# A change to a kernel

A Trainium2 kernel in raw Bass. Each change is traced through the code before it is run; then its result is given, and at the end why.

## The inputs

From the reference program:

~~~python
kernel_name = 'mk_conv_preact_d2_conv_nhwc256_f8c1e7'
~~~

The reference program's inputs, by name, type and shape:

~~~text
x: float32 [1, 128, 256, 256]
L0_conv_ln_w: float32 [128, 256, 256]
L0_conv_ln_b: float32 [128, 256, 256]
L0_conv_wq: float32 [256, 128]
L0_conv_wk: float32 [256, 128]
L0_conv_wv: float32 [256, 128]
L0_conv_wb: float32 [4, 128]
L0_conv_wg_w: float32 [256, 128]
L0_conv_wg_b: float32 [256]
L0_conv_wrep_w: float32 [128, 256]
L0_conv_wrep_b: float32 [128]
L1_conv_nonbatched_bias: float32 [1, 8, 256, 256]
L1_conv_Wq: float32 [256, 256]
L1_conv_Wk: float32 [256, 256]
L1_conv_Wv: float32 [256, 256]
L1_conv_Wg: float32 [256, 256]
L1_conv_gating_bias: float32 [256]
L1_conv_Wo: float32 [256, 256]
L1_conv_bo: float32 [256]
~~~

## The kernel

This version passes the check below. Parts that the changes do not touch are left out, as marked.

~~~python
from contextlib import ExitStack
import concourse.bass as bass
from concourse import mybir
ALU = mybir.AluOpType
# ... lines 5 to 10 stand in the diff
GROUPS = 32
EPS_NORM = 1e-5
def wait(eng, sem, value):
    if isinstance(value, int) and value <= 0:
        return
    eng.wait_ge(sem, value)
def each_row(eng, rows, blk, row):
    n = rows // blk
    row(-1, blk - 1, False, False, True)
    for k in range(blk):
# ... lines 21 to 27 left out
def two_layers(nc, x, ln_w, ln_b, wq0, wk0, wv0, wg0, wb0, wg0_b, wrep, wrep_b,
               pair_bias1, wq1, wk1, wv1, wg1, wg1_b, wo1, bo1, ident, out):
    C, H, W = x.shape
    JT = W // P
    NH0 = wb0.shape[1]
    D0 = wq0.shape[1] // NH0
    NH1 = pair_bias1.shape[0]
    D1 = wq1.shape[1] // NH1
    D = W
    MT = wq0.shape[1] // P
    GS = W // GROUPS
    COUNT = float(C * H * GS)
    SCALE0 = float(D0) ** -0.5
    SCALE1 = float(D1) ** -0.5
    QR = 4
    CH = QR * W
    NCH = H // QR
    PR = 2
    PW = PR * W
    NP = H // PR
    NR1 = C
    BW = 32
    with ExitStack() as ctx:
        def sb(name, shape, dt=F32):
            return ctx.enter_context(nc.sbuf_tensor(name, shape, dt))
        def sem(name):
            return ctx.enter_context(nc.semaphore(name))
        ps = ctx.enter_context(nc.psum_tensor("ps", [P, 8, BANK], F32))
# ... lines 56 to 62 stand in the diff
        wq0_sb, wk0_sb, wv0_sb, wg0_sb = (sb(n, [P, MT * P]) for n in ("wq0_sb", "wk0_sb", "wv0_sb", "wg0_sb"))
        wb0_sb = sb("wb0_sb", [P, BW])
        wrep_sb = sb("wrep_sb", [P, MT, C])
        gb0 = sb("gb0", [P, MT])
        gb1 = sb("gb1", [P, MT])
# ... lines 68 to 73 stand in the diff
        abuf = sb("abuf", [P, 3, 2, CH])
        xa, wa, ba = (abuf[:, a] for a in range(3))
        ya, sq = (sb(n, [P, 2, CH]) for n in ("ya", "sq"))
        prod = sb("prod", [3 * BW, 2, CH])
        sum0 = sb("sum0", [P, 2, CH])
        bias_parts = nc.dram_tensor("bias_parts", [3, NH0, H, W], F32, kind="Internal").ap()
        gsum = sb("gsum", [P, 2, GROUPS])
        gtot = sb("gtot", [P, 2, GROUPS])
        st = sb("st", [P, 8, GROUPS])
        tall = sb("tall", [P, 4])
        mean_r, rstd_r = sb("mean_r", [P, PR, W]), sb("rstd_r", [P, PR, W])
        parts_sb = abuf[:].rearrange("p a n (m t k) -> p a (n m) t k", t=JT, k=W)
        x_in, w_in, b_in, xln, xres, x1 = (
# ... lines 87 to 109 stand in the diff
        a_stored = [sem("a_stored0"), sem("a_stored1")]
        st_step, st_red, st_mm = sem("st_step"), sem("st_red"), sem("st_mm")
        st_var, st_sqrt = sem("st_var"), sem("st_sqrt")
# ... lines 113 to 120 stand in the diff
        c_stored = [sem("c_stored0"), sem("c_stored1")]
        e_loaded = [sem("e_loaded0"), sem("e_loaded1")]
        e_stored = [sem("e_stored0"), sem("e_stored1")]
        def by_pair(a):
            return a.rearrange("c (p r) j -> p c (r j)", r=PR)
        def by_chunk(a):
            return a.rearrange("c (n r) j -> n c (r j)", r=QR)
        x_c, w_c, b_c = by_chunk(x), by_chunk(ln_w), by_chunk(ln_b)
        x_p, w_p, b_p, x1_p = by_pair(x), by_pair(ln_w), by_pair(ln_b), by_pair(x1_dram)
        parts_c = bias_parts.rearrange("a h (n r) j -> n a h (r j)", r=QR)
        x1_l = x1_dram.rearrange("b (t l) d -> b l t d", t=JT)
        out_l = out.rearrange("b (t l) d -> b l t d", t=JT)
        weight_loads = [
            (ident_sb[:], ident), (wq0_sb[:], wq0), (wk0_sb[:], wk0), (wv0_sb[:], wv0), (wg0_sb[:], wg0),
            (wrep_sb[:], wrep.rearrange("(t p) o -> p t o", p=P)),
            (gb0[:], wg0_b), (gb1[:], wg1_b), (rb0[:], wrep_b),
            (wq1_sb[:], wq1.rearrange("(t p) o -> p t o", p=P)),
            (wk1_sb[:], wk1.rearrange("(t p) o -> p t o", p=P)),
            (wv1_sb[:], wv1.rearrange("(t p) o -> p t o", p=P)),
            (wg1_sb[:], wg1.rearrange("(t p) o -> p t o", p=P)),
            (wo1_sb[:], wo1.rearrange("(t p) o -> p t o", p=P)),
        ]
# ... lines 143 to 150 stand in the diff
            sp.wait_ge(consts_set, 1)
            sp.dma_start(wb0_sb[:, 0:NH0], wb0).then_inc(wb0_in, 16)
            def load_chunk(n, par):
                wait(sp, a_mm, n - 1)
                sp.sem_inc(sp_seen, 1)
                wait(sp, a_sum, n * 2)
                sp.dma_start(xa[:, par], x_c[n]).then_inc(a_loaded[par], 16)
                sp.dma_start(wa[:, par], w_c[n]).then_inc(a_loaded[par], 16)
                sp.dma_start(ba[:, par], b_c[n]).then_inc(a_loaded[par], 16)
            def store_products(n, par):
                wait(sp, a_out, n + 1)
                for a in range(3):
                    sp.dma_start(parts_c[n, a], prod[a * BW:a * BW + NH0, par]).then_inc(a_stored[par], 16)
            load_chunk(0, 0)
            load_chunk(1, 1)
            for dst, src in weight_loads:
                sp.dma_start(dst, src).then_inc(weights_in, 16)
# ... lines 168 to 177 left out
            for a in range(3):
                for t in range(JT):
# ... lines 180 to 182 left out
            def load_pair(p, par):
                wait(sp, S0["res"], p - 1)
                sp.dma_start(x_in[:, par], x_p[p]).then_inc(c_loaded[par], 16)
                sp.dma_start(w_in[:, par], w_p[p]).then_inc(c_loaded[par], 16)
                sp.dma_start(b_in[:, par], b_p[p]).then_inc(c_loaded[par], 16)
            def store_pair(p, par):
                wait(sp, S0["fin"], p * 2 + 2)
# ... lines 190 to 201 left out
            def load_row(r, par):
                wait(sp, S1["res"], r - 1)
                sp.dma_start(r_in[:, par], x1_l[r]).then_inc(e_loaded[par], 16)
            def store_row(r, par):
                wait(sp, S1["fin"], r + 1)
                sp.dma_start(out_l[r], y_sb[:, par]).then_inc(e_stored[par], 16)
            for r in range(LAG):
                load_row(r, r % 2)
            with sp.Fori(LAG // 2, NR1 // 2) as i:
                for par in range(2):
                    load_row(i * 2 + par, par)
                    store_row(i * 2 + par - LAG, par)
            for r in range(NR1 - LAG, NR1):
                store_row(r, r % 2)
            for par in range(2):
                sp.wait_ge(e_stored[par], 16 * (NR1 // 2))
        @block.gpsimd
# ... lines 219 to 243 stand in the diff
                wait(pool, S0["sstep"], p * 3)
                nc.gpsimd.tensor_tensor(sqr[:], x1[:, par], x1[:, par], ALU.mult).then_inc(S0["sstep"], 1)
                nc.gpsimd.tensor_tensor(sum1[:, 0], sum1[:, 0], x1[:, par], ALU.add).then_inc(S0["sstep"], 1)
                pool.wait_ge(S0["sstep"], p * 3 + 1)
                nc.gpsimd.tensor_tensor(sum1[:, 1], sum1[:, 1], sqr[:], ALU.add).then_inc(S0["sstep"], 1)
            def residual_pair(i, par):
                p = i * 2 + par
                wait(pool, S0["fin"], p * 2 - 2)
                pool.sem_inc(S0["seen"], 1)
                nc.gpsimd.tensor_scalar(xres[:, par], x_in[:, par], 1.0, rb0[:, 0:1], ALU.mult, ALU.add
                                        ).then_inc(S0["res"], 1)
# ... lines 255 to 265 left out
            mean1 = mean_r[:, 0:1, :].to_broadcast([P, JT, D])
            rstd1 = rstd_r[:, 0:1, :].to_broadcast([P, JT, D])
            def norm_row(i, par):
                r = i * 2 + par
                pool.wait_ge(e_loaded[par], i * 16 + 16)
                wait(pool, S1["xt"], r - 1)
                nc.gpsimd.tensor_tensor(xn[:, par], r_in[:, par], mean1, ALU.subtract).then_inc(S1["nstep"], 1)
                pool.wait_ge(S1["nstep"], r + 1)
                nc.gpsimd.tensor_tensor(xn[:, par], xn[:, par], rstd1, ALU.mult).then_inc(S1["ln"], 1)
            def residual_row(r, par):
                wait(pool, S1["fin"], r - 1)
                nc.gpsimd.tensor_tensor(r_b[:, par], r_in[:, par], bo1_sb[:], ALU.add).then_inc(S1["res"], 1)
            pool.wait_ge(stats_ready[1], 1)
            norm_row(0, 0)
            norm_row(0, 1)
            residual_row(0, 0)
            with pool.Fori(1, NR1 // 2) as i:
                for par in range(2):
                    norm_row(i, par)
                    residual_row(i * 2 + par - 1, 1 - par)
            residual_row(NR1 - 1, 1)
# ... lines 287 to 292 stand in the diff
                pe.wait_ge(a_prod, n + 1)
                for half in range(CH // BANK):
                    cols = slice(half * BANK, (half + 1) * BANK)
                    for a, src in enumerate((ya, wa, ba)):
                        last = mm(psA[par][a * BW:(a + 1) * BW, half, :], wb0_sb[:], src[:, par, cols],
                                  start=True, stop=True)
                last.then_inc(a_mm, 1)
            pe.wait_ge(wb0_in, 16)
            products(0, 0, 0)
            products(1, 0, 1)
            with pe.Fori(1, NCH // 2) as i:
                for par in range(2):
                    products(i * 2 + par, i, par)
            def totals(k):
                pe.wait_ge(st_red, 2 * k + 2)
                mm(ps[:, 4, 0:2 * GROUPS], ones[:], gsum[:].rearrange("p s g -> p (s g)"),
                   start=True, stop=True).then_inc(st_mm, 1)
# ... lines 310 to 315 stand in the diff
                if h == 0:
                    pe.wait_ge(S["qe"], r + 1)
                    pe.wait_ge(S["ke"], r + 1)
# ... lines 319 to 326 stand in the diff
                wait(pe, S["pt"], g - 1)
                for t in range(JT):
                    for u in range(JT):
# ... lines 330 to 357 stand in the diff
                    if nxt and h == 0:
# ... lines 359 to 393 stand in the diff
                                      start=(m == 0), stop=(m == MT - 1))
                        last.then_inc(S0["out"], 1)
            each_row(pe, H, 4, row0)
            totals(1)
# ... lines 398 to 409 stand in the diff
                                                           xn[:, par, t, m * P:(m + 1) * P], ident_sb[:])
# ... lines 411 to 457 stand in the diff
            each_row(pe, NR1, 2, row1)
        @block.scalar
        def _(act):
            def chunk(n, i, par):
                act.wait_ge(a_loaded[par], i * 48 + 48)
                wait(act, a_sum, n * 2)
                nc.scalar.activation(sq[:, par], xa[:, par], ACT.Square).then_inc(a_sq, 1)
                act.wait_ge(a_mm, n + 1)
                wait(act, a_stored[par], i * 48)
                nc.scalar.activation(prod[:, par].rearrange("p (h n) -> p h n", n=BANK), psA[par],
                                     ACT.Copy).then_inc(a_out, 1)
            chunk(0, 0, 0)
            chunk(1, 0, 1)
            with act.Fori(1, NCH // 2) as i:
                for par in range(2):
                    chunk(i * 2 + par, i, par)
            def sqrt_of(col, n, count):
                act.wait_ge(st_var, count)
                nc.scalar.activation(st[:, col, 0:n], st[:, col - 1, 0:n], ACT.Sqrt).then_inc(st_sqrt, 1)
            sqrt_of(1, GROUPS, 1)
            sqrt_of(5, 1, 2)
            act.wait_ge(setup_done, SETUP_OPS)
            def exponentials(S, r, h, nh, par):
# ... lines 481 to 494 stand in the diff
                last.then_inc(S["ge"], 1)
            def row0(b, k, prv, cur, nxt):
                r = b * 4 + k
                par = (k + 1) % 2
                for h in range(NH0):
                    if cur:
# ... lines 501 to 514 stand in the diff
                r = b * 2 + k
                par = (k + 1) % 2
# ... lines 517 to 532 stand in the diff
            nc.vector.memset(sum0[:], 0.0).then_inc(a_sum, 2)
            def chunk(n, i, par):
                dve.wait_ge(a_loaded[par], i * 48 + 48)
                wait(dve, a_mm, n - 1)
                nc.vector.tensor_tensor(ya[:, par], xa[:, par], wa[:, par], ALU.mult).then_inc(a_prod, 1)
                dve.wait_ge(a_sum, n * 2 + 2)
                nc.vector.tensor_tensor(sum0[:, 0], sum0[:, 0], xa[:, par], ALU.add).then_inc(a_sum, 1)
                dve.wait_ge(a_sq, n + 1)
                nc.vector.tensor_tensor(sum0[:, 1], sum0[:, 1], sq[:, par], ALU.add).then_inc(a_sum, 1)
            chunk(0, 0, 0)
# ... lines 543 to 546 left out
            done = [0]
            def then(instruction):
                done[0] += 1
                instruction.then_inc(st_step, 1)
                dve.wait_ge(st_step, done[0])
            v = nc.vector
            mean, ex2, var = st[:, 6, :], st[:, 7, :], st[:, 0, :]
            def inverse_root(col, n, to):
                a, root, t = st[:, col, 0:n], st[:, col + 1, 0:n], st[:, col + 2, 0:n]
                then(v.reciprocal(to, root))
                then(v.tensor_tensor(t, to, to, ALU.mult))
                then(v.tensor_tensor(t, t, a, ALU.mult))
                then(v.tensor_scalar(t, t, -0.5, 1.5, ALU.mult, ALU.add))
                then(v.tensor_tensor(to, to, t, ALU.mult))
            def group_stats(sums, rows, k):
                for s in range(2):
                    v.tensor_reduce(gsum[:, s, :], sums[:, s, :].rearrange("p (r g e) -> p g r e", r=rows, e=GS),
                                    AX.XY, ALU.add).then_inc(st_red, 1)
                dve.wait_ge(st_mm, k + 1)
                then(v.tensor_scalar(st[:, 6:8, :], ps[:, 4, 0:2 * GROUPS].rearrange("p (s g) -> p s g", s=2),
                                     1.0 / COUNT, None, ALU.mult))
                then(v.tensor_tensor(st[:, 3, :], mean, mean, ALU.mult))
                then(v.tensor_tensor(st[:, 3, :], ex2, st[:, 3, :], ALU.subtract))
# ... lines 570 to 572 left out
            v.tensor_scalar(var, st[:, 3, :], EPS_NORM, None, ALU.add).then_inc(st_var, 1)
            dve.wait_ge(st_var, 1)
            dve.wait_ge(st_sqrt, 1)
            gr = gtot[:, 0, :]
            inverse_root(0, GROUPS, gr)
            then(v.tensor_tensor(st[:, 2, :], gr, gr, ALU.mult))
            then(v.tensor_tensor(st[:, 2, :], st[:, 2, :], st[:, 3, :], ALU.mult))
            then(v.tensor_reduce(tall[:, 0:1], st[:, 2, :], AX.X, ALU.add))
            v.tensor_scalar(st[:, 4, 0:1], tall[:, 0:1], 1.0 / GROUPS, EPS_NORM, ALU.mult, ALU.add
# ... lines 582 to 585 left out
            then(v.reciprocal(inverse_root_1, st[:, 5, 0:1]))
            then(v.tensor_tensor(tall[:, 2:3], inverse_root_1, inverse_root_1, ALU.mult))
            then(v.tensor_tensor(tall[:, 2:3], tall[:, 2:3], st[:, 4, 0:1], ALU.mult))
            then(v.tensor_scalar(tall[:, 2:3], tall[:, 2:3], -0.5, 1.5, ALU.mult, ALU.add))
            then(v.tensor_tensor(inverse_root_1, inverse_root_1, tall[:, 2:3], ALU.mult))
            then(v.tensor_scalar(gr, gr, inverse_root_1, None, ALU.mult))
            def spread(r):
                for dst, src in ((mean_r, mean), (rstd_r, gr)):
                    then(v.tensor_copy(dst[:, r, :].rearrange("p (g e) -> p g e", e=GS),
                                       src.unsqueeze(2).to_broadcast([P, GROUPS, GS])))
            for r in range(PR):
                spread(r)
            dve.wait_ge(parts_in, 16 * 3 * JT)
            parts = [parts_sb[:, a].rearrange("p h t k -> p (h t) k") for a in range(3)]
            wide = [P, NH0 * JT, W]
            then(v.tensor_tensor(parts[1], parts[1], mean_r[:, 0:1, :].to_broadcast(wide), ALU.mult))
            then(v.tensor_tensor(parts[0], parts[0], parts[1], ALU.subtract))
            then(v.tensor_tensor(parts[0], parts[0], rstd_r[:, 0:1, :].to_broadcast(wide), ALU.mult))
            flat = [parts_sb[:, a].rearrange("p h t k -> p (h t k)") for a in (0, 2)]
            v.scalar_tensor_tensor(out=nbias0[:].rearrange("p h t k -> p (h t k)"), in0=flat[0], scalar=-1.0,
                                   in1=flat[1], op0=ALU.mult, op1=ALU.subtract).then_inc(bias_ready, 1)
            dve.wait_ge(bias_ready, 1)
            v.tensor_copy(tall[:, 3:4], tall[:, 1:2]).then_inc(stats_ready[0], 1)
            dve.wait_ge(setup_done, SETUP_OPS)
            dve.wait_ge(consts_set, CONSTS)
            def bias_and_max(S, r, h, nh, par, nbias):
                dve.wait_ge(S["s"], r * nh + h + 1)
                dve.sem_inc(S["seen"], 1)
                for t in range(JT):
# ... lines 615 to 652 stand in the diff
                        dve.wait_ge(S0["out"], r)
                        if half == 0:
                            i = b - (k == 0)
                            dve.wait_ge(S0["res"], i * 2 + pair + 1)
                            wait(dve, S0["sstep"], (i * 2 + pair - 1) * 3)
                            wait(dve, c_stored[pair], i * 16)
                        v.tensor_tensor(x1[:, pair, half * W:(half + 1) * W], psJ[1][:, 0, :],
                                        xres[:, pair, half * W:(half + 1) * W], ALU.add).then_inc(S0["fin"], 1)
            each_row(dve, H, 4, row0)
            dve.wait_ge(S0["sstep"], NP * 3)
            group_stats(sum1, PR, 1)
            v.tensor_scalar(var, st[:, 3, :], EPS_NORM, None, ALU.add).then_inc(st_var, 1)
            dve.wait_ge(st_var, 3)
            dve.wait_ge(st_sqrt, 3)
            inverse_root(0, GROUPS, gr)
            spread(0)
# ... lines 669 to 692 stand in the diff
    import concourse.bacc as _bacc
    from concourse import mybir as _mybir
    from concourse.bass_utils import run_bass_kernel_spmd as _run
    def a(name):
        return _np.asarray(inputs[name])
    C, H, W = a("x").shape[1:]
    nh0 = a("L0_conv_wb").shape[0]
    hc0 = a("L0_conv_wq").shape[0]
    given = {
        "x": a("x")[0], "ln_w": a("L0_conv_ln_w"), "ln_b": a("L0_conv_ln_b"),
# ... lines 703 to 719 left out
    args.append(nc.dram_tensor("out_0_dram", (C, H, W), _mybir.dt.float32, kind="ExternalOutput").ap())
    two_layers(nc, *args)
    r = _run(nc, [arrays], core_ids=[0])
    return r.results[0]["out_0_dram"].reshape(1, C, H, W)
~~~

## The check

Each version is built for the chip and then run in the instruction-level simulator with its race detector on. The run must end, and the outputs must be finite and agree with the reference within bounds. A version can fail by a data race, a semaphore race, a deadlock, NaN or inf, wrong values, a read of memory that it has not written, or a refusal by the build. The simulator fills memory that was never written with NaN and refuses most reads of bytes that still belong to an earlier tile.

## Change 1, to the kernel above

~~~diff
--- before.py
+++ after.py
@@ -5,6 +5,7 @@
 ACT = mybir.ActivationFunctionType
 AX = mybir.AxisListType
 F32 = mybir.dt.float32
+F16 = mybir.dt.float16
 P = 128
 BANK = 512
 BIG = 3.0e38
@@ -56,7 +57,7 @@
         psS = [ps[:, b, :].rearrange("p (t k) -> p t k", t=JT) for b in (0, 1)]
         psT = [ps[:, b, :].rearrange("p (t j) -> p t j", t=JT) for b in (2, 3)]
         psJ = [ps[:, b, :].rearrange("p (t j) -> p t j", t=2) for b in (4, 5)]
-        psO = [ps[:, b, :] for b in (6, 7)]
+        psO = [ps[:, b, :].rearrange("p (m j) -> p m j", m=2) for b in (6, 7)]
         psA = [ps[0:3 * BW, b:b + 2, :] for b in (0, 2)]
         ident_sb = sb("ident_sb", [P, P])
         ones = sb("ones", [P, P])
@@ -68,6 +69,8 @@
         rb0 = sb("rb0", [P, 1])
         wq1_sb, wk1_sb, wv1_sb, wg1_sb, wo1_sb = (
             sb(n, [P, MT, D]) for n in ("wq1_sb", "wk1_sb", "wv1_sb", "wg1_sb", "wo1_sb"))
+        split0 = {n: sb(f"{n}0_parts", [P, 2, MT * P], F16) for n in "qkvg"}
+        split1 = {n: sb(f"{n}1_parts", [P, 2, MT, D], F16) for n in "qkvg"}
         bo1_sb = sb("bo1_sb", [P, JT, D])
         nbias0 = sb("nbias0", [P, NH0, JT, W])
         nbias1 = sb("nbias1", [P, NH1, JT, W])
@@ -87,23 +90,28 @@
             sb(n, [P, 2, PW]) for n in ("x_in", "w_in", "b_in", "xln", "xres", "x1"))
         sqr = sb("sqr", [P, PW])
         sum1 = sb("sum1", [P, 2, PW])
-        q_sb, k_sb, th_sb = (sb(n, [P, 2, MT, W]) for n in ("q_sb", "k_sb", "th_sb"))
-        v0_sb = sb("v0_sb", [P, 2, JT, NH0, D0 + 1])
-        v1_sb = sb("v1_sb", [P, 2, JT, NH1, D1 + 1])
+        xparts = sb("xparts", [P, 2, 2, PW], F16)
+        q_sb, k_sb = (sb(n, [P, 2, 2, MT, W], F16) for n in ("q_sb", "k_sb"))
+        th_sb = sb("th_sb", [P, 2, MT, W])
+        v_sb = sb("v_sb", [P, 2, JT, MT * P])
         p_sb = sb("p_sb", [P, 2, JT, W])
-        pT_sb = sb("pT_sb", [P, 2, JT, W])
+        pT_sb = sb("pT_sb", [P, NH1, JT, W])
         nmax = sb("nmax", [P, 2, 2 * NH1])
-        rinv = sb("rinv", [P, JT, NH1])
-        on_sb = sb("on_sb", [P, JT, MT * P])
+        rsum = sb("rsum", [P, 2, 2 * NH1])
+        rinv = sb("rinv", [P, 2 * NH1])
+        rwide = sb("rwide", [P, JT, MT * P])
+        gr_sb = sb("gr_sb", [P, MT, W])
         og_sb = sb("og_sb", [P, MT, W])
-        r_in, xn, r_b, y_sb = (sb(n, [P, 2, JT, D]) for n in ("r_in", "xn", "r_b", "y_sb"))
-        xnT = sb("xnT", [P, MT, W])
+        r_in, xn, r_b, y_sb = (buf[:, n].rearrange("p (b t d) -> p b t d", b=2, t=JT)
+                               for buf in (ya, sq) for n in range(2))
+        xnT = sb("xnT", [P, 2, MT, W], F16)
         x1_dram = nc.dram_tensor("x1_dram", [C, H, W], F32, kind="Internal").ap()
         sp_seen = sem("sp_seen")
         wb0_in = sem("wb0_in")
         weights_in = sem("weights_in")
         consts_set = sem("consts_set")
         setup_done = sem("setup_done")
+        split_step = sem("split_step")
         a_loaded = [sem("a_loaded0"), sem("a_loaded1")]
         a_prod, a_sum, a_sq = sem("a_prod"), sem("a_sum"), sem("a_sq")
         a_mm, a_out = sem("a_mm"), sem("a_out")
@@ -113,8 +121,8 @@
         parts_in, bias_ready = sem("parts_in"), sem("bias_ready")
         stats_ready = [sem("stats_ready0"), sem("stats_ready1")]
         def layer_sems(n):
-            names = ("s", "t", "av", "q", "k", "v", "g", "ot", "out", "max", "exp", "qe", "ke", "ve", "ge", "pt",
-                     "den", "on", "gate", "fin", "nstep", "ln", "sstep", "res", "xt", "xte", "seen")
+            names = ("s", "t", "av", "q", "k", "v", "g", "r", "out", "max", "exp", "qh", "qe", "kh", "ke", "ve", "ge",
+                     "pt", "den", "wide", "gr", "gate", "fin", "xh", "nstep", "ln", "sstep", "res", "xt", "xte", "seen")
             return {k: sem(f"l{n}_{k}") for k in names}
         S0, S1 = layer_sems(0), layer_sems(1)
         c_loaded = [sem("c_loaded0"), sem("c_loaded1")]
@@ -143,8 +151,8 @@
         weight_loads += [(bo1_sb[:, t, :], bo1.partition_broadcast(P)) for t in range(JT)]
         weight_loads += [(nbias1[:, h], pair_bias1[h].rearrange("(t p) k -> p t k", p=P)) for h in range(NH1)]
         WEIGHTS = 16 * len(weight_loads)
-        CONSTS = 5
-        SETUP_OPS = 3
+        CONSTS = 3
+        SETUP_OPS = 4
         block = ctx.enter_context(nc.Block())
         @block.sync
         def _(sp):
@@ -219,25 +227,41 @@
         def _(pool):
             nc.gpsimd.memset(wb0_sb[:], 0.0).then_inc(consts_set, 1)
             nc.gpsimd.memset(ones[:], 1.0).then_inc(consts_set, 1)
-            nc.gpsimd.memset(v0_sb[:], 2.0).then_inc(consts_set, 1)
-            nc.gpsimd.memset(v1_sb[:], 2.0).then_inc(consts_set, 1)
             nc.gpsimd.memset(sum1[:], 0.0).then_inc(consts_set, 1)
             pool.wait_ge(weights_in, WEIGHTS)
             nc.gpsimd.tensor_scalar(nbias1[:], nbias1[:], -1.0, 0.0, ALU.mult, ALU.add).then_inc(setup_done, 1)
             nc.gpsimd.tensor_scalar(gb0[:], gb0[:], 0.5, 0.0, ALU.mult, ALU.add).then_inc(setup_done, 1)
             nc.gpsimd.tensor_scalar(gb1[:], gb1[:], 0.5, 0.0, ALU.mult, ALU.add).then_inc(setup_done, 1)
+            nc.gpsimd.tensor_scalar(wv0_sb[:], wv0_sb[:], 0.5, 0.0, ALU.mult, ALU.add).then_inc(split_step, 1)
+            nc.gpsimd.tensor_scalar(wv1_sb[:], wv1_sb[:], 0.5, 0.0, ALU.mult, ALU.add).then_inc(split_step, 1)
+            pool.wait_ge(split_step, 2)
+            whole = [(wq0_sb, split0["q"]), (wk0_sb, split0["k"]), (wv0_sb, split0["v"]), (wg0_sb, split0["g"]),
+                     (wq1_sb, split1["q"]), (wk1_sb, split1["k"]), (wv1_sb, split1["v"]), (wg1_sb, split1["g"])]
+            for w, parts in whole:
+                nc.gpsimd.tensor_scalar(parts[:, 0], w[:], 1.0, 0.0, ALU.mult, ALU.add).then_inc(split_step, 1)
+            pool.wait_ge(split_step, 2 + len(whole))
+            for w, parts in whole:
+                last = nc.gpsimd.tensor_tensor(parts[:, 1], w[:], parts[:, 0], ALU.subtract)
+            last.then_inc(setup_done, 1)
             mean, rstd = mean_r[:].rearrange("p r j -> p (r j)"), rstd_r[:].rearrange("p r j -> p (r j)")
             def norm_pair(i, par):
                 p = i * 2 + par
                 pool.wait_ge(c_loaded[par], i * 48 + 48)
                 wait(pool, S0["g"], p * 2 - 2)
                 nc.gpsimd.tensor_tensor(xln[:, par], x_in[:, par], mean, ALU.subtract).then_inc(S0["nstep"], 1)
-                pool.wait_ge(S0["nstep"], p * 3 + 1)
+                pool.wait_ge(S0["nstep"], p * 5 + 1)
                 nc.gpsimd.tensor_tensor(xln[:, par], xln[:, par], rstd, ALU.mult).then_inc(S0["nstep"], 1)
-                pool.wait_ge(S0["nstep"], p * 3 + 2)
+                pool.wait_ge(S0["nstep"], p * 5 + 2)
                 nc.gpsimd.tensor_tensor(xln[:, par], xln[:, par], w_in[:, par], ALU.mult).then_inc(S0["nstep"], 1)
-                pool.wait_ge(S0["nstep"], p * 3 + 3)
-                nc.gpsimd.tensor_tensor(xln[:, par], xln[:, par], b_in[:, par], ALU.add).then_inc(S0["ln"], 1)
+                pool.wait_ge(S0["nstep"], p * 5 + 3)
+                nc.gpsimd.tensor_tensor(xln[:, par], xln[:, par], b_in[:, par], ALU.add).then_inc(S0["nstep"], 1)
+                pool.wait_ge(S0["nstep"], p * 5 + 4)
+                pool.sem_inc(S0["seen"], 1)
+                nc.gpsimd.tensor_scalar(xparts[:, par, 0], xln[:, par], 1.0, 0.0, ALU.mult, ALU.add
+                                        ).then_inc(S0["nstep"], 1)
+                pool.wait_ge(S0["nstep"], p * 5 + 5)
+                nc.gpsimd.tensor_tensor(xparts[:, par, 1], xln[:, par], xparts[:, par, 0], ALU.subtract
+                                        ).then_inc(S0["ln"], 1)
             def sum_pair(i, par):
                 p = i * 2 + par
                 wait(pool, S0["fin"], p * 2 + 2)
@@ -287,6 +311,7 @@
         @block.tensor
         def _(pe):
             mm = nc.tensor.matmul
+            PARTS = ((0, 0), (0, 1), (1, 0))
             def products(n, i, par):
                 wait(pe, a_out, n - 1)
                 pe.wait_ge(a_loaded[par], i * 48 + 48)
@@ -310,6 +335,7 @@
             pe.wait_ge(consts_set, CONSTS)
             totals(0)
             pe.wait_ge(weights_in, WEIGHTS)
+            pe.wait_ge(setup_done, SETUP_OPS)
             pe.wait_ge(bias_ready, 1)
             def scores(S, r, h, nh, d, par):
                 g = r * nh + h
@@ -319,8 +345,9 @@
                 wait(pe, S["exp"], g * 2 - 2)
                 m, lo = h * d // P, h * d % P
                 for t in range(JT):
-                    last = mm(psS[h % 2][:, t, :], q_sb[lo:lo + d, par, m, t * P:(t + 1) * P],
-                              k_sb[lo:lo + d, par, m, :], start=True, stop=True)
+                    for n, (a, b) in enumerate(PARTS):
+                        last = mm(psS[h % 2][:, t, :], q_sb[lo:lo + d, par, a, m, t * P:(t + 1) * P],
+                                  k_sb[lo:lo + d, par, b, m, :], start=(n == 0), stop=(n == 2))
                 last.then_inc(S["s"], 1)
             def turn_probs(S, g, h):
                 pe.wait_ge(S["exp"], g * 2 + 2)
@@ -330,28 +357,34 @@
                         last = nc.tensor.transpose(psT[h % 2][:, u, t * P:(t + 1) * P],
                                                    p_sb[:, h % 2, t, u * P:(u + 1) * P], ident_sb[:])
                 last.then_inc(S["t"], 1)
-            def weigh_values(S, r, h, nh, d, v, par):
-                g = r * nh + h
-                pe.wait_ge(S["pt"], g + 1)
-                if h == 0:
+            def weigh_values(S, r, half, nh, d, par):
+                pe.wait_ge(S["pt"], r * nh + (half + 1) * nh // 2)
+                if half == 0:
                     pe.wait_ge(S["ve"], r + 1)
-                    wait(pe, S["on"], r)
-                for t in range(JT):
-                    for u in range(JT):
-                        last = mm(psO[t][:, h * (d + 1):(h + 1) * (d + 1)], pT_sb[:, h % 2, u, t * P:(t + 1) * P],
-                                  v[:, par, u, h, :], start=(u == 0), stop=(u == JT - 1))
+                    wait(pe, S["gate"], r - 1)
+                for u in range(JT):
+                    for h in range(half * nh // 2, (half + 1) * nh // 2):
+                        m, lo = h * d // P, h * d % P
+                        last = mm(psO[par][lo:lo + d, m, :], v_sb[:, par, u, h * d:(h + 1) * d], pT_sb[:, h, u, :],
+                                  start=(u == 0), stop=(u == JT - 1), skip_group_check=True)
                 last.then_inc(S["av"], 1)
-            def turn_outputs(S, r, bank):
-                pe.wait_ge(S["on"], r + 1)
+            def turn_sums(S, r, bank):
+                pe.wait_ge(S["wide"], r + 1)
                 for m in range(MT):
                     for t in range(JT):
                         last = nc.tensor.transpose(psJ[bank][:, m, t * P:(t + 1) * P],
-                                                   on_sb[:, t, m * P:(m + 1) * P], ident_sb[:])
-                last.then_inc(S["ot"], 1)
+                                                   rwide[:, t, m * P:(m + 1) * P], ident_sb[:])
+                last.then_inc(S["r"], 1)
             def row0(b, k, prv, cur, nxt):
                 r = b * 4 + k
                 k1 = (k + 1) % 4
-                xr = xln[:, k1 // 2, (k1 % 2) * W:(k1 % 2 + 1) * W]
+                xr = [xparts[:, k1 // 2, a, (k1 % 2) * W:(k1 % 2 + 1) * W] for a in range(2)]
+                def project(bank, w):
+                    for m in range(MT):
+                        for n, (a, c) in enumerate(PARTS):
+                            last = mm(psJ[bank][:, m, :], w[:, a, m * P:(m + 1) * P], xr[c],
+                                      start=(n == 0), stop=(n == 2))
+                    return last
                 for h in range(NH0):
                     if cur:
                         scores(S0, r, h, NH0, D0, k % 2)
@@ -359,35 +392,35 @@
                         if k1 % 2 == 0:
                             pe.wait_ge(S0["ln"], (b + (k == 3)) * 2 + k1 // 2 + 1)
                         wait(pe, S0["ge"], r + 1)
-                        for m in range(MT):
-                            last = mm(psJ[0][:, m, :], wq0_sb[:, m * P:(m + 1) * P], xr, start=True, stop=True)
-                        last.then_inc(S0["q"], 1)
+                        project(0, split0["q"]).then_inc(S0["q"], 1)
                     if nxt and h == 1:
                         wait(pe, S0["fin"], r - 1)
-                        for m in range(MT):
-                            last = mm(psJ[1][:, m, :], wk0_sb[:, m * P:(m + 1) * P], xr, start=True, stop=True)
-                        last.then_inc(S0["k"], 1)
+                        project(1, split0["k"]).then_inc(S0["k"], 1)
                     if nxt and h == 2:
-                        pe.wait_ge(S0["qe"], r + 2)
+                        pe.wait_ge(S0["ke"], r + 2)
                         for t in range(JT):
-                            last = mm(psJ[0][:, t, :], xr[:, t * P:(t + 1) * P], wv0_sb[:], start=True, stop=True)
+                            for n, (a, c) in enumerate(PARTS):
+                                last = mm(psJ[1][:, t, :], xr[a][:, t * P:(t + 1) * P], split0["v"][:, c, :],
+                                          start=(n == 0), stop=(n == 2))
                         last.then_inc(S0["v"], 1)
                     if nxt and h == 3:
-                        pe.wait_ge(S0["ve"], r + 2)
-                        for m in range(MT):
-                            last = mm(psJ[0][:, m, :], wg0_sb[:, m * P:(m + 1) * P], xr, start=True, stop=True)
-                        last.then_inc(S0["g"], 1)
+                        if prv:
+                            pe.wait_ge(S0["gr"], r)
+                        else:
+                            pe.wait_ge(S0["qe"], r + 2)
+                        project(0, split0["g"]).then_inc(S0["g"], 1)
                     if (cur and h >= 1) or (prv and h == 0):
                         turn_probs(S0, r * NH0 + h - 1, (h - 1) % 2)
-                    if prv and h == 2:
+                    if cur and h == 3:
+                        weigh_values(S0, r, 0, NH0, D0, k % 2)
+                    if prv and h == 1:
+                        weigh_values(S0, r - 1, 1, NH0, D0, (k - 1) % 2)
                         if nxt:
-                            pe.wait_ge(S0["ke"], r + 2)
-                        turn_outputs(S0, r - 1, 1)
-                    if cur and h >= 2:
-                        weigh_values(S0, r, h - 2, NH0, D0, v0_sb, k % 2)
-                    if prv and h < 2:
-                        weigh_values(S0, r - 1, NH0 - 2 + h, NH0, D0, v0_sb, (k - 1) % 2)
+                            pe.wait_ge(S0["qe"], r + 2)
+                        turn_sums(S0, r - 1, 0)
                     if prv and h == 3:
+                        if nxt:
+                            pe.wait_ge(S0["ve"], r + 2)
                         pe.wait_ge(S0["gate"], r)
                         for m in range(MT):
                             last = mm(psJ[1][:, 0, :], wrep_sb[:, m, :], og_sb[:, m, :],
@@ -398,12 +431,19 @@
             def row1(b, k, prv, cur, nxt):
                 r = b * 2 + k
                 par = (k + 1) % 2
+                def project(bank, w):
+                    for m in range(MT):
+                        for c in range(MT):
+                            for n, (a, e) in enumerate(PARTS):
+                                last = mm(psJ[bank][:, m, :], w[:, a, c, m * P:(m + 1) * P], xnT[:, e, c, :],
+                                          start=(c + n == 0), stop=(c == MT - 1 and n == 2))
+                    return last
                 for h in range(NH1):
                     if cur:
                         scores(S1, r, h, NH1, D1, k % 2)
                     if nxt and h == 0:
                         pe.wait_ge(S1["ln"], r + 2)
-                        wait(pe, S1["fin"], r - 1)
+                        wait(pe, S1["ge"], r + 1)
                         for m in range(MT):
                             for t in range(JT):
                                 last = nc.tensor.transpose(psJ[0][:, m, t * P:(t + 1) * P],
@@ -411,47 +451,42 @@
                         last.then_inc(S1["xt"], 1)
                     if nxt and h == 1:
                         pe.wait_ge(S1["xte"], r + 2)
-                        wait(pe, S1["ge"], r + 1)
-                        for m in range(MT):
-                            for c in range(MT):
-                                last = mm(psJ[1][:, m, :], wq1_sb[:, c, m * P:(m + 1) * P], xnT[:, c, :],
-                                          start=(c == 0), stop=(c == MT - 1))
-                        last.then_inc(S1["q"], 1)
+                        wait(pe, S1["fin"], r - 1)
+                        project(1, split1["q"]).then_inc(S1["q"], 1)
                     if nxt and h == 2:
-                        for m in range(MT):
-                            for c in range(MT):
-                                last = mm(psJ[0][:, m, :], wk1_sb[:, c, m * P:(m + 1) * P], xnT[:, c, :],
-                                          start=(c == 0), stop=(c == MT - 1))
-                        last.then_inc(S1["k"], 1)
+                        project(0, split1["k"]).then_inc(S1["k"], 1)
                     if nxt and h == 3:
                         pe.wait_ge(S1["qe"], r + 2)
                         for t in range(JT):
                             for c in range(MT):
-                                last = mm(psJ[1][:, t, :], xnT[:, c, t * P:(t + 1) * P], wv1_sb[:, c, :],
-                                          start=(c == 0), stop=(c == MT - 1))
+                                for n, (a, e) in enumerate(PARTS):
+                                    last = mm(psJ[1][:, t, :], xnT[:, a, c, t * P:(t + 1) * P],
+                                              split1["v"][:, e, c, :],
+                                              start=(c + n == 0), stop=(c == MT - 1 and n == 2))
                         last.then_inc(S1["v"], 1)
-                    if nxt and h == 4:
-                        pe.wait_ge(S1["ve"], r + 2)
-                        for m in range(MT):
-                            for c in range(MT):
-                                last = mm(psJ[1][:, m, :], wg1_sb[:, c, m * P:(m + 1) * P], xnT[:, c, :],
-                                          start=(c == 0), stop=(c == MT - 1))
-                        last.then_inc(S1["g"], 1)
+                    if nxt and h == 5:
+                        if prv:
+                            pe.wait_ge(S1["gr"], r)
+                        else:
+                            pe.wait_ge(S1["ke"], r + 2)
+                        project(0, split1["g"]).then_inc(S1["g"], 1)
                     if (cur and h >= 1) or (prv and h == 0):
                         turn_probs(S1, r * NH1 + h - 1, (h - 1) % 2)
                     if prv and h == 3:
                         if nxt:
                             pe.wait_ge(S1["ke"], r + 2)
-                        turn_outputs(S1, r - 1, 0)
-                    if cur and h >= 2:
-                        weigh_values(S1, r, h - 2, NH1, D1, v1_sb, k % 2)
-                    if prv and h < 2:
-                        weigh_values(S1, r - 1, NH1 - 2 + h, NH1, D1, v1_sb, (k - 1) % 2)
-                    if prv and h == 5:
+                        turn_sums(S1, r - 1, 0)
+                    if cur and h == 5:
+                        weigh_values(S1, r, 0, NH1, D1, k % 2)
+                    if prv and h == 1:
+                        weigh_values(S1, r - 1, 1, NH1, D1, (k - 1) % 2)
+                    if prv and h == 6:
+                        if nxt:
+                            pe.wait_ge(S1["ve"], r + 2)
                         pe.wait_ge(S1["gate"], r)
                         for t in range(JT):
                             for m in range(MT):
-                                last = mm(psJ[0][:, t, :], og_sb[:, m, t * P:(t + 1) * P], wo1_sb[:, m, :],
+                                last = mm(psJ[1][:, t, :], og_sb[:, m, t * P:(t + 1) * P], wo1_sb[:, m, :],
                                           start=(m == 0), stop=(m == MT - 1))
                         last.then_inc(S1["out"], 1)
             pe.wait_ge(stats_ready[1], 1)
@@ -481,14 +516,14 @@
                 act.wait_ge(S["max"], r * nh + h + 1)
                 for t in range(JT):
                     nc.scalar.activation(p_sb[:, h % 2, t, :], psS[h % 2][:, t, :], ACT.Exp,
-                                         bias=nmax[:, par, 2 * h + t:2 * h + t + 1], scale=-1.0
-                                         ).then_inc(S["exp"], 1)
+                                         bias=nmax[:, par, 2 * h + t:2 * h + t + 1], scale=-1.0,
+                                         accum_out=rsum[:, par, 2 * h + t:2 * h + t + 1]).then_inc(S["exp"], 1)
             def copy_turned(S, g, h):
                 act.wait_ge(S["t"], g + 1)
-                nc.scalar.activation(pT_sb[:, h % 2], psT[h % 2], ACT.Copy).then_inc(S["pt"], 1)
+                nc.scalar.activation(pT_sb[:, h], psT[h % 2], ACT.Copy).then_inc(S["pt"], 1)
             def gates(S, r, bank, par, half_bias):
                 act.wait_ge(S["g"], r + 1)
-                wait(act, S["gate"], r - 1)
+                wait(act, S["gr"], r - 1)
                 for m in range(MT):
                     last = nc.scalar.activation(th_sb[:, par, m, :], psJ[bank][:, m, :], ACT.Tanh,
                                                 bias=half_bias[:, m:m + 1], scale=0.5)
@@ -501,14 +536,14 @@
                         exponentials(S0, r, h, NH0, k % 2)
                     if nxt and h == 0:
                         act.wait_ge(S0["q"], r + 2)
-                        nc.scalar.activation(q_sb[:, par], psJ[0], ACT.Copy, scale=-SCALE0).then_inc(S0["qe"], 1)
+                        nc.scalar.activation(q_sb[:, par, 0], psJ[0], ACT.Copy, scale=-SCALE0).then_inc(S0["qh"], 1)
                     if nxt and h == 1:
                         act.wait_ge(S0["k"], r + 2)
-                        nc.scalar.activation(k_sb[:, par], psJ[1], ACT.Copy).then_inc(S0["ke"], 1)
+                        nc.scalar.activation(k_sb[:, par, 0], psJ[1], ACT.Copy).then_inc(S0["kh"], 1)
                     if nxt and h == 3:
                         gates(S0, r + 1, 0, par, gb0)
                     if (cur and h >= 1) or (prv and h == 0):
-                        copy_turned(S0, r * NH0 + h - 1, (h - 1) % 2)
+                        copy_turned(S0, r * NH0 + h - 1, (h - 1) % NH0)
             each_row(act, H, 4, row0)
             sqrt_of(1, GROUPS, 3)
             def row1(b, k, prv, cur, nxt):
@@ -517,16 +552,19 @@
                 for h in range(NH1):
                     if cur:
                         exponentials(S1, r, h, NH1, k % 2)
+                    if nxt and h == 0:
+                        act.wait_ge(S1["xt"], r + 2)
+                        nc.scalar.activation(xnT[:, 0], psJ[0], ACT.Copy).then_inc(S1["xh"], 1)
                     if nxt and h == 1:
                         act.wait_ge(S1["q"], r + 2)
-                        nc.scalar.activation(q_sb[:, par], psJ[1], ACT.Copy, scale=-SCALE1).then_inc(S1["qe"], 1)
+                        nc.scalar.activation(q_sb[:, par, 0], psJ[1], ACT.Copy, scale=-SCALE1).then_inc(S1["qh"], 1)
                     if nxt and h == 2:
                         act.wait_ge(S1["k"], r + 2)
-                        nc.scalar.activation(k_sb[:, par], psJ[0], ACT.Copy).then_inc(S1["ke"], 1)
-                    if nxt and h == 4:
-                        gates(S1, r + 1, 1, par, gb1)
+                        nc.scalar.activation(k_sb[:, par, 0], psJ[0], ACT.Copy).then_inc(S1["kh"], 1)
+                    if nxt and h == 5:
+                        gates(S1, r + 1, 0, par, gb1)
                     if (cur and h >= 1) or (prv and h == 0):
-                        copy_turned(S1, r * NH1 + h - 1, (h - 1) % 2)
+                        copy_turned(S1, r * NH1 + h - 1, (h - 1) % NH1)
             each_row(act, NR1, 2, row1)
         @block.vector
         def _(dve):
@@ -615,38 +653,47 @@
                     last = v.tensor_tensor_reduce(psS[h % 2][:, t, :], psS[h % 2][:, t, :], nbias[:, h, t, :], 1.0, BIG,
                                            ALU.add, ALU.min, nmax[:, par, 2 * h + t:2 * h + t + 1])
                 last.then_inc(S["max"], 1)
-            def divide(S, r, nh, d):
-                dve.wait_ge(S["av"], (r + 1) * nh)
-                o = [psO[t][:, 0:nh * (d + 1)].rearrange("p (h e) -> p h e", e=d + 1) for t in range(JT)]
-                for t in range(JT):
-                    v.reciprocal(rinv[:, t, 0:nh], o[t][:, :, d]).then_inc(S["den"], 1)
-                for t in range(JT):
-                    dve.wait_ge(S["den"], r * 2 + 2)
-                    last = v.tensor_tensor(on_sb[:, t, :].rearrange("p (h e) -> p h e", e=d), o[t][:, :, 0:d],
-                                           rinv[:, t, 0:nh].unsqueeze(2).to_broadcast([P, nh, d]), ALU.mult)
-                last.then_inc(S["on"], 1)
+            def invert_sums(S, r, nh, par):
+                dve.wait_ge(S["exp"], (r + 1) * nh * 2)
+                v.reciprocal(rinv[:, 0:nh * JT], rsum[:, par, 0:nh * JT]).then_inc(S["den"], 1)
+                dve.wait_ge(S["den"], r + 1)
+                v.tensor_copy(rwide[:].rearrange("p t (h e) -> p t h e", h=nh),
+                              rinv[:, 0:nh * JT].rearrange("p (h t) -> p t h", t=JT).unsqueeze(3)
+                              .to_broadcast([P, JT, nh, MT * P // nh])).then_inc(S["wide"], 1)
             def apply_gates(S, r, bank, par):
-                dve.wait_ge(S["ot"], r + 1)
+                dve.wait_ge(S["r"], r + 1)
                 dve.wait_ge(S["ge"], r + 1)
-                v.scalar_tensor_tensor(out=og_sb[:].rearrange("p m j -> p (m j)"),
+                v.scalar_tensor_tensor(out=gr_sb[:].rearrange("p m j -> p (m j)"),
                                        in0=th_sb[:, par].rearrange("p m j -> p (m j)"), scalar=1.0,
                                        in1=psJ[bank].rearrange("p m j -> p (m j)"),
-                                       op0=ALU.add, op1=ALU.mult).then_inc(S["gate"], 1)
-            def copy_values(S, r, bank, par, v_sb, d):
+                                       op0=ALU.add, op1=ALU.mult).then_inc(S["gr"], 1)
+                dve.wait_ge(S["av"], (r + 1) * 2)
+                dve.wait_ge(S["gr"], r + 1)
+                v.tensor_tensor(og_sb[:], psO[par], gr_sb[:], ALU.mult).then_inc(S["gate"], 1)
+            def copy_values(S, r, bank, par):
                 dve.wait_ge(S["v"], r + 1)
-                v.tensor_copy(v_sb[:, par, :, :, 0:d], psJ[bank].rearrange("p t (h e) -> p t h e", e=d)
-                              ).then_inc(S["ve"], 1)
+                v.tensor_copy(v_sb[:, par], psJ[bank]).then_inc(S["ve"], 1)
+            def low_part(dst, high, src, scale, done, sem_low, count):
+                dve.wait_ge(done, count)
+                v.scalar_tensor_tensor(out=dst.rearrange("p m j -> p (m j)"), in0=src.rearrange("p m j -> p (m j)"),
+                                       scalar=scale, in1=high.rearrange("p m j -> p (m j)"),
+                                       op0=ALU.mult, op1=ALU.subtract).then_inc(sem_low, 1)
             def row0(b, k, prv, cur, nxt):
                 r = b * 4 + k
+                par = (k + 1) % 2
                 for h in range(NH0):
+                    if prv and h == 1:
+                        invert_sums(S0, r - 1, NH0, par)
                     if prv and h == 2:
-                        divide(S0, r - 1, NH0, D0)
-                    if prv and h == 3:
-                        apply_gates(S0, r - 1, 1, (k - 1) % 2)
+                        apply_gates(S0, r - 1, 0, par)
                     if cur:
                         bias_and_max(S0, r, h, NH0, k % 2, nbias0)
+                    if nxt and h == 0:
+                        low_part(q_sb[:, par, 1], q_sb[:, par, 0], psJ[0], -SCALE0, S0["qh"], S0["qe"], r + 2)
+                    if nxt and h == 1:
+                        low_part(k_sb[:, par, 1], k_sb[:, par, 0], psJ[1], 1.0, S0["kh"], S0["ke"], r + 2)
                     if nxt and h == 2:
-                        copy_values(S0, r + 1, 0, (k + 1) % 2, v0_sb, D0)
+                        copy_values(S0, r + 1, 1, par)
                     if prv and h == 3:
                         kp = (k - 1) % 4
                         pair, half = kp // 2, kp % 2
@@ -669,24 +716,27 @@
             v.tensor_copy(tall[:, 3:4], gr[:, 0:1]).then_inc(stats_ready[1], 1)
             def row1(b, k, prv, cur, nxt):
                 r = b * 2 + k
+                par = (k + 1) % 2
                 for h in range(NH1):
-                    if prv and h == 2:
-                        divide(S1, r - 1, NH1, D1)
+                    if prv and h == 1:
+                        invert_sums(S1, r - 1, NH1, par)
                     if prv and h == 4:
-                        apply_gates(S1, r - 1, 0, (k - 1) % 2)
+                        apply_gates(S1, r - 1, 0, par)
                     if cur:
                         bias_and_max(S1, r, h, NH1, k % 2, nbias1)
                     if nxt and h == 0:
-                        dve.wait_ge(S1["xt"], r + 2)
-                        v.tensor_copy(xnT[:], psJ[0]).then_inc(S1["xte"], 1)
+                        low_part(xnT[:, 1], xnT[:, 0], psJ[0], 1.0, S1["xh"], S1["xte"], r + 2)
+                    if nxt and h == 1:
+                        low_part(q_sb[:, par, 1], q_sb[:, par, 0], psJ[1], -SCALE1, S1["qh"], S1["qe"], r + 2)
+                    if nxt and h == 2:
+                        low_part(k_sb[:, par, 1], k_sb[:, par, 0], psJ[0], 1.0, S1["kh"], S1["ke"], r + 2)
                     if nxt and h == 3:
-                        copy_values(S1, r + 1, 1, (k + 1) % 2, v1_sb, D1)
-                    if prv and h == 5:
-                        par = (k - 1) % 2
+                        copy_values(S1, r + 1, 1, par)
+                    if prv and h == 6:
                         dve.wait_ge(S1["out"], r)
                         dve.wait_ge(S1["res"], r)
                         wait(dve, e_stored[par], (b - (k == 0)) * 16)
-                        v.tensor_tensor(y_sb[:, par], psJ[0], r_b[:, par], ALU.add).then_inc(S1["fin"], 1)
+                        v.tensor_tensor(y_sb[:, par], psJ[1], r_b[:, par], ALU.add).then_inc(S1["fin"], 1)
             each_row(dve, NR1, 2, row1)
 def kernel(**inputs):
     import numpy as _np
~~~

### Trace

**Step 1. The hunks.**
- F16 is added. psO (banks 6, 7) becomes [P, 2, 256].
- split0 and split1 (fp16 high and low weights), xparts, fp16 q_sb/k_sb with a part axis, v_sb, pT_sb with NH1 slots, rsum, rwide, gr_sb and a two-part xnT are new or reshaped. r_in, xn, r_b and y_sb become views of ya and sq.
- Semaphores: split_step, qh, kh, xh, r, wide and gr are added; ot and on go. CONSTS is 3 and SETUP_OPS is 4.
- Pool: two memsets go, wv is halved, the weights are split, and norm_pair grows to five nstep counts plus ln.
- PE: three-term products, a transposed weigh_values in two halves, turn_sums, and new bank choices. In row0, V moves from bank 4 (psJ[0]) to bank 5 (psJ[1]), and turn_sums goes to bank 4.
- ACT: accum_out into rsum, high copies, pT_sb by head. DVE: invert_sums, the two-stage apply_gates, low_part, copy_values.

**Step 2. Setup counts.** consts_set receives wb0, ones and sum1: 3 = CONSTS. setup_done receives nbias1, gb0, gb1 and the last low part: 4. split_step is waited at 2, then at 10, matching two halvings and eight high parts. The last Pool subtraction cannot complete on any core before that core has done its earlier ones, since each core works in order. The old ones column held 2.0; halving wv gives the same factor. PE now waits `pe.wait_ge(setup_done, SETUP_OPS)`. These close.

**Step 3. norm_pair.** For p = 0 the nstep waits are 1 to 5; for p = 1 they are 6 to 10, with five increments per pair. The xparts overwrite for p follows g ≥ 2p − 2, so rows up to 2p − 3 have been projected, and g is the last projection of a row. Closed by `wait(pool, S0["g"], p * 2 - 2)`.

**Step 4. Aliases and space.** ya[:, n] has CH = 1024 = 2·2·256 elements, so the views fit. SP loads r_in only after layer 0's fin chain, which follows every phase A reader of ya and sq. The printed buffers sum to about 199,000 bytes per partition, roughly 14 KB under 208 KiB.

**Step 5. weigh_values.** Layer 0 half 0 writes heads 0 and 1 at m = 0, partitions 0–63 and 64–127; half 1 writes m = 1. Does a start destroy an open sum? The Trainium skill's PSUM page says the first matmul clears bits, not data, over the bank's written quadrants. Open heads lie in different quadrants (32 partitions each in layer 1), and the m = 0 sums are finished when m = 1 starts. Bank reuse waits `wait(pe, S["gate"], r - 1)`. v_sb and pT_sb are both F32, and q and k are both F16, so no operand mixes arise.

**Step 6. pT_sb and rsum.** Copying head 0 of row r+1 waits for its transpose, issued after half 0 of row r was weighed. Head 2 of row r+1 is transposed at h = 3, after `weigh_values(S0, r - 1, 1, ...)` at h = 1. rsum of row r−1 is inverted on DVE before row r+1's maxima let ACT write that parity again. rwide's rewrite follows `dve.wait_ge(S["r"], r + 1)` of the previous row.

**Step 7. Bank 4 in layer 0, middle row r.** q waits ge ≥ r+1. ACT reads q (qh), then DVE reads it after qh (qe). turn_sums waits qe ≥ r+2. g waits gr ≥ r. Near the end, with nxt false, turn_sums lacks the qe wait; weigh half 1 waits pt for row r−1 head 3, whose copy follows the gates in ACT order. Closed.

**Step 8. Bank 5 in layer 0, middle row.** k waits fin ≥ r−1. V waits ke ≥ r+2. The out product waits ve ≥ r+2. So V's reader is cleared through out, and out through fin. This closure needs an out product between V and the next k.

**Step 9. Bank 5, first rows.** At r = −1, cur and prv are false. PE issues q, k, V (bank 5, v = 1), and at h = 3 takes the else branch, `pe.wait_ge(S0["qe"], r + 2)`, that is qe ≥ 1, then g. No out is issued. DVE executes `v.tensor_copy(v_sb[:, par], psJ[bank])` with bank = 1 once v ≥ 1, raising ve to 1.

At r = 0, h = 0: scores waits qe ≥ 1 and ke ≥ 1; both come from DVE operations before copy_values. k1 = 1, so ln is not waited. ge ≥ 1 is waited; ACT's gates depend on g and on no DVE result here, since `wait(act, S["gr"], r - 1)` is −1. At h = 1: scores(g = 1) waits exp ≥ 0, which is skipped. Then `wait(pe, S0["fin"], r - 1)` is −1 and skipped, and `project(1, split0["k"])` writes bank 5.

Which wait covers ve ≥ 1? The first that names `ve` is `pe.wait_ge(S["ve"], r + 1)` in weigh_values at h = 3, too late. So the DVE read of row 0's V and PE's write of row 1's k share bank 5 with no order. The skipped lines of each_row cannot help: prv work at h = 1 also follows the project call, and the printed first call gives prv = False.

**Step 10. Is this the only trip?** At r = 1, scores(g = 5) waits exp ≥ 8, which includes head 3 of row 0; its maximum on DVE follows copy_values of row 1. Covered. From r = 2 fin covers it. In layer 1, q into bank 5 at r = 0 waits xte ≥ 2, which DVE raises after copying row 0's values. Covered there.

Before the change V lay in bank 4 and g waited ve, so the gap is new.

**Step 11. Deadlock look.** In DVE row r, h = 1 needs the row r−1 exponentials; h = 2 needs r and av from PE h = 1, which waits wide and qe, already issued by DVE. fin at h = 3 needs out, which needs gate and ve. No cycle appears.

**Step 12. Forecast.** The values look right and the counts agree. The fault is the unordered pair on bank 5 at r = 0. In time the copy may well end before k starts, because g and the tanh lie between, yet no semaphore says so. The PSUM page calls concurrent access to one bank and quadrant a collision, and a race detector that follows waits should report it. The forecast is a data race.

Verdict before the run: it fails with a data race (chance of passing: 22 in 100).

### Result

The version failed with a data race.

~~~text
PsumBankConflict: PSUM bank conflict (core 0): PE WRITE(ps) and the earlier DVE READ(ps) both use PSUM bank 5, partitions 0-31, and nothing orders them: the earlier instruction is DVE instruction #227 and engine PE is only synchronized with DVE instructions through #226.
Prior Instruction I-4289 : DVE TensorCopy wait:S[l0_v]>=1 out=[dt.float32@v_sb_set:[[1024, 128], [1, 512]]] in=[dt.float32@ps_set+2560:[[4096, 128], [1, 512]]]  update:S[l0_ve]++1
Current Instruction I-656 :  PE Matmult out=[dt.float32@ps_set+2560:[[4096, 128], [1, 256]]] in=[dt.float16@xparts_set+256:[[2048, 128], [1, 256]], dt.float16@k0_parts_set:[[512, 128], [1, 128]]] start_tensor_calc=True stop_tensor_calc=False tile_size=(128, 128) tile_position=(0, 0) 
~~~

## Trying a fix

Step 9 found this. DVE #227, the `TensorCopy` raising `l0_ve` after `l0_v`>=1, reads bank 5 for row 0; PE's `Matmult` on `k0_parts_set` is row 1's k, ordered only through DVE #226. The k projection must itself wait for the preceding values copy.

~~~diff
--- before.py
+++ after.py
@@ -396,4 +396,5 @@
                     if nxt and h == 1:
                         wait(pe, S0["fin"], r - 1)
+                        wait(pe, S0["ve"], r + 1)
                         project(1, split0["k"]).then_inc(S0["k"], 1)
                     if nxt and h == 2:
~~~

At r = 0 the new wait asks for ve >= 1, which is the copy of row 0's values; at r = -1 it is skipped. That copy depends on PE work of the preceding row only, so no cycle arises, and later rows already imply the count through fin or exp. Layer 1's first q is covered by xte >= 2. The remaining risk is a later race or a value error that this early stop hid. Chance of passing: 84 in 100.

The patched version passed the check.

The run confirms that the added `ve` wait removes the race in the simulator; the patched version was not run on a chip. It is a cure, needed at r = 0 and redundant later, and gives up only the unsafe overlap. By reading, the `else` branch before g, with `ve` >= r + 2, is another place (not run), so the wait need not stand at the k projection itself. In the forecast, "Layer 1's first q" is false: that q waits for `xte` 1; the second, at r = 0, waits for 2.

## Why change 1 failed

The deciding rule is the simulator's: two engines' accesses to one bank and quadrant conflict when nothing orders them; the Trainium skill's PSUM page says that two engines that access one bank and quadrant at the same time collide, with no arbitration. Before the change, g's `pe.wait_ge(S0["ve"], r + 2)` came ahead of the next k in PE order. A chip has the same missing order. The row 0 g product and two tanh operations give the copy time, so actual harm is unclear (not run).

The trace in hindsight. The forecast of a data race was right, and step 9, which decided it, holds. Recounted for step 10: scores(5) waits `exp` 5·2 - 2 = 8. For step 4: the buffers sum to 198,628 bytes against about 212,800. Step 4's order of `r_in` loads rests on left-out SP lines, and step 9's `prv` at r = 0 on left-out `each_row` lines, though `prv` work at h = 1 follows the k product anyway. The patched version's pass settles, for the simulator, the doubts on deadlock, values and space in steps 4, 5 and 11.

To carry over. When a product moves to another PSUM bank in a software pipeline, find for the bank's next writer the wait, or chain of waits, that covers the moved product's reader, and test it on the first trips, where a wait on an older row has a count of zero or less and is skipped.
